# A change to a kernel

A Trainium2 kernel in raw Bass. Each change is traced through the code before it is run; then its result is given, and at the end why.

## The inputs

From the reference program:

~~~python
kernel_name = 'mk_cond_resid_d2_seqx_r4_4a3a72'
~~~

The reference program's inputs, by name, type and shape:

~~~text
x: float32 [32, 64, 512]
cond_2048: float32 [32, 512]
L0_cond_W_ih: float32 [512, 1536]
L0_cond_W_hh: float32 [512, 1536]
L0_cond_b_ih: float32 [1536]
L0_cond_b_hh: float32 [1536]
L1_cond_rms_weight: float32 [512]
L1_cond_Wk: float32 [512, 512]
L1_cond_Wo: float32 [512, 512]
L1_cond_ln_gamma: float32 [512]
L1_cond_ln_beta: float32 [512]
~~~

## The kernel

This version passes the check below.

~~~python
from contextlib import ExitStack
import concourse.bass as bass
from concourse import mybir
F32 = mybir.dt.float32
F32R = mybir.dt.float32r
ALU = mybir.AluOpType
ACT = mybir.ActivationFunctionType
AX = mybir.AxisListType
B, T, D = 32, 64, 512
P = 128
NJ = D // P
G3 = 3 * P
Q = P // B
NQ = T // Q
S = 8
NB = T // S
C = 16
DVE_SHARE = 6
DVE_SQUARES = ((S, S + DVE_SHARE), (0, DVE_SHARE))
EPS = 1e-6
def gru_block_attention(nc, x_rec_d, x_t_d, cond_d, w_ih_d, w_hh_d, b_ih_d, b_hh_d, rms_d, wk_t_d, wo_t_d, gamma_d,
                        beta_d, out):
    ctx = ExitStack()
    with ctx:
        def sb(name, shape, dt=F32):
            return ctx.enter_context(nc.sbuf_tensor(name, shape, dt))
        def pb(name):
            return ctx.enter_context(nc.psum_tensor(name, [P, 512], F32))
        def sem(name):
            return ctx.enter_context(nc.semaphore(name))
        w_hh = sb("w_hh", [P, NJ, 3 * D])
        w_ih_hi = sb("w_ih_hi", [P, NJ, 3 * D], F32R)
        w_ih_lo = sb("w_ih_lo", [P, NJ, 3 * D], F32R)
        wk_t = sb("wk_t", [P, NJ, D])
        wo_t = sb("wo_t", [P, NJ, D])
        b_in = sb("b_in", [P, 3 * D])
        ident = sb("ident", [P, P])
        same_b = sb("same_b", [P, P])
        own_n = sb("own_n", [P, NJ])
        gamma = sb("gamma", [P, P])
        beta = sb("beta", [P, P])
        wq = sb("wq", [P, D])
        wq_rec = sb("wq_rec", [P, P])
        half = sb("half", [P, 2])
        bhh_n = sb("bhh_n", [P, P])
        x_t = sb("x_t", [P, NJ, P])
        xt_hi = sb("xt_hi", [P, NJ, P], F32R)
        xt_lo = sb("xt_lo", [P, NJ, P], F32R)
        gi_tok = sb("gi_tok", [P, 2, G3])
        gi = sb("gi", [P, 2, Q * G3])
        hist = sb("hist", [P, S, P])
        h_t = sb("h_t", [P, P])
        rz, n = sb("rz", [P, 2 * P]), sb("n", [P, P])
        r, z = rz[:, 0:P], rz[:, P:2 * P]
        zh = sb("zh", [P, P])
        x1 = sb("x1", [P, Q, P])
        sums = sb("sums", [P, Q])
        keys_sq, keys_wq = sb("keys_sq", [P, D]), sb("keys_wq", [P, D])
        bs = sb("bs", [P, 2, P])
        h_sum = sb("h_sum", [P, P])
        br_cur, br_turned = sb("br_cur", [P, P]), sb("br_turned", [P, P])
        xb_all = sb("xb_all", [P, T, P])
        cx_all = sb("cx_all", [P, T, P])
        br_all = sb("br_all", [P, NB * P])
        br_t = sb("br_t", [P, NJ, NB * B])
        ones = sb("ones", [2, P])
        scalar_warm = sb("scalar_warm", [P, 1])
        wo_sum = sb("wo_sum", [P, NJ])
        key_ss, key_dot = sb("key_ss", [P, 2]), sb("key_dot", [P, 2])
        key_rms, score = sb("key_rms", [P, 2]), sb("score", [P, 2])
        score_n = sb("score_n", [P, 2, NJ])
        bias_rows = xb_all[0:2, 48:60, :].rearrange("p t u -> p (t u)")
        q_row, q_row_rec = keys_sq[:], keys_wq[:, 0:P]
        end = w_hh[:].rearrange("p k n -> p (k n)")
        att_w = end[:, 0:7 * P].rearrange("p (n u) -> p n u", u=P)
        att_first, att_t = (end[:, c * P:(c + 1) * P] for c in range(7, 9))
        cp = end[:, 10 * P:11 * P]
        squares = end[:, 11 * P:27 * P].rearrange("p (t u) -> p t u", u=P)
        dve_squares = end[:, 27 * P:39 * P].rearrange("p (t u) -> p t u", u=P)
        sumsq, var, dev, rstd, fix = (end[:, 39 * P + c * T:39 * P + (c + 1) * T] for c in range(5))
        small = end[:, 39 * P + 5 * T:]
        last_key = small[:, 0:2]
        last_var, last_rms, neg_max, prob_sum, top_max, denom = (small[:, c:c + 1] for c in range(2, 8))
        top = small[:, 8:10]
        share = small[:, 10:12]
        probs = small[:, 16:16 + NB - 1]
        w_stage = xb_all[:, 0:48, :].rearrange("p t u -> p (t u)").rearrange("p (k n) -> p k n", k=NJ)
        first_tok = cx_all[:, 0:12, :].rearrange("p t u -> p (t u)").rearrange("p (j n) -> p j n", j=NJ)
        gates_ps, keys_ps = pb("gates_ps"), pb("keys_ps")
        gi_ps = [pb("gi_ps0"), pb("gi_ps1")]
        small_ps, third_ps, fourth_ps = pb("small_ps"), pb("third_ps"), pb("fourth_ps")
        bias_ps = [gates_ps, keys_ps, small_ps]
        first_gi_ps = [gi_ps[0], gi_ps[1], third_ps, fourth_ps]
        w_ih_in = [sem(f"w_ih_in{k}") for k in range(NJ)]
        w_hh_in = [sem(f"w_hh_in{k}") for k in range(NJ)]
        bias_in, consts_in, wk_in, wo_in, bhh_in, h0_in = (
            sem("bias_in"), sem("consts_in"), sem("wk_in"), sem("wo_in"), sem("bhh_in"), sem("h0_in"))
        x_t_ready = sem("x_t_ready")
        x_res_ready = sem("x_res_ready")
        gi_first = [sem(f"gi_first{t}") for t in range(Q)]
        gi_moved = [sem("gi_moved0"), sem("gi_moved1")]
        warmed, bias_spread = sem("warmed"), sem("bias_spread")
        bias_made, made = sem("bias_made"), sem("made")
        w_hi_ready, w_lo_ready = sem("w_hi_ready"), sem("w_lo_ready")
        b_in_ready, wq_ready = sem("b_in_ready"), sem("wq_ready")
        x_hi_ready, x_lo_ready = sem("x_hi_ready"), sem("x_lo_ready")
        gi_done, gi_tok_ready = sem("gi_done"), sem("gi_tok_ready")
        gates_ready, ht_ready = sem("gates_ready"), sem("ht_ready")
        seeded = sem("seeded")
        n_pre_ready = [sem("n_pre_ready0"), sem("n_pre_ready1")]
        rz_ready, n_ready = sem("rz_ready"), sem("n_ready")
        rh_ready = sem("rh_ready")
        terms_ready = sem("terms_ready")
        h_ready = sem("h_ready")
        x1_ready, sums_ready, mean_ready, cx_ready = (
            sem("x1_ready"), sem("sums_ready"), sem("mean_ready"), sem("cx_ready"))
        xb_ready, bs_ready = sem("xb_ready"), sem("bs_ready")
        br_ready, turned_ready, br_saved = sem("br_ready"), sem("turned_ready"), sem("br_saved")
        wo_summed, wo_centred, pre_step = sem("wo_summed"), sem("wo_centred"), sem("pre_step")
        keys_ready, key_sq_ready, key_dot_ready, key_var_ready, key_rms_ready = (
            sem("keys_ready"), sem("key_sq_ready"), sem("key_dot_ready"), sem("key_var_ready"), sem("key_rms_ready"))
        last_keys_ready, last_dot_ready, last_sq_ready, last_sums_ready, last_var_ready, last_rms_ready = (
            sem("last_keys_ready"), sem("last_dot_ready"), sem("last_sq_ready"), sem("last_sums_ready"),
            sem("last_var_ready"), sem("last_rms_ready"))
        score_ready, scores_ps_ready, max_ready, probs_ready = (
            sem("score_ready"), sem("scores_ps_ready"), sem("max_ready"), sem("probs_ready"))
        top_step, share_ready, denom_step = sem("top_step"), sem("share_ready"), sem("denom_step")
        att_step, att_t_ready, first_proj_ready, last_proj_ready = (
            sem("att_step"), sem("att_t_ready"), sem("first_proj_ready"), sem("last_proj_ready"))
        cp_step, cp_ready = sem("cp_step"), sem("cp_ready")
        u_dve, u_pool, u_pe = sem("u_dve"), sem("u_pool"), sem("u_pe")
        act_squared, dve_squared = sem("act_squared"), sem("dve_squared")
        var_summed, var_ready, dev_ready, refine_step = (
            sem("var_summed"), sem("var_ready"), sem("dev_ready"), sem("refine_step"))
        scaled, act_scaled, out_pool, out_dve = sem("scaled"), sem("act_scaled"), sem("out_pool"), sem("out_dve")
        out_stored = sem("out_stored")
        def wait(eng, s, value):
            if not (isinstance(value, int) and value <= 0):
                eng.wait_ge(s, value)
        def chunk(w, k, j):
            return w[:, k, :].rearrange("p (g j u) -> p j g u", g=3, j=NJ)[:, j]
        def over_steps(row, steps=Q):
            return row[:, None, :].broadcast_to([P, steps, P])
        u_ps = {2: [gates_ps, third_ps], 3: [gi_ps[0], gi_ps[1], keys_ps, fourth_ps]}
        def u_of(c, t):
            if c == 3 or c == 2 and t < S:
                return u_ps[c][t // Q][:, (t % Q) * P:(t % Q + 1) * P]
            return cx_all[:, c * C + t, :]
        def u_count(c, t):
            if c == 0:
                return u_dve, t // Q + 1
            if c == 3 or c == 2 and t < S:
                return u_pe, (c - 2) * 2 + t // Q + 1
            return u_pool, c + t // S
        block = ctx.enter_context(nc.Block())
        @block.sync
        def _(sp):
            def move_gi(i, s):
                idx, pos = i * S + s + 5, s + 5
                q, j = i * 2 + pos // Q, pos % Q
                slot, tok = (pos // Q) % 2, pos % 2
                wait(sp, gi_tok_ready, idx + 1)
                if j == 0 and not (isinstance(q, int) and q < 2):
                    wait(sp, n_pre_ready[1], (q - 1) * Q)
                sp.dma_start(gi[j * B:(j + 1) * B, slot, :], gi_tok[:, tok, :]).then_inc(gi_moved[tok], 16)
            def move_first_gi(t, j):
                if t == 0:
                    wait(sp, gi_tok_ready, j + 1)
                sp.dma_start(gi[j * B:(j + 1) * B, 0, t * G3:(t + 1) * G3], first_tok[t:P:Q, j, :]
                             ).then_inc(gi_first[t], 16)
            def load_ahead(quad):
                wait(sp, x_lo_ready, quad)
                sp.dma_start(x_t[:], x_t_d[:, bass.ds(quad * NJ, NJ), :]).then_inc(x_t_ready, 16)
            def load_residual(quad):
                wait(sp, xb_ready, quad)
                wait(sp, cx_ready, quad)
                wait(sp, bs_ready, quad)
                sp.dma_start(x1[:], x_rec_d[:, bass.ds(quad * Q, Q), :]).then_inc(x_res_ready, 16)
            def steps(i, first=False, last=False):
                for s in range(S):
                    if first and s == 2:
                        sp.dma_start(wo_t[:], wo_t_d.rearrange("(k p) n -> p k n", p=P)).then_inc(wo_in, 16)
                    if first and s == 5:
                        sp.dma_start(wk_t[:], wk_t_d.rearrange("(k p) n -> p k n", p=P)).then_inc(wk_in, 16)
                    if s % Q == 0 and not last:
                        load_ahead(i * 2 + s // Q + 2)
                    if s % Q == 2:
                        load_residual(i * 2 + s // Q)
                    if not (last and i * S + s + 5 >= T):
                        move_gi(i, s)
            def load_w_ih(k):
                sp.dma_start(w_stage[:, k, :], w_ih_d[k * P:(k + 1) * P, :]).then_inc(w_ih_in[k], 16)
            sp.wait_ge(bias_made, 1)
            sp.dma_start(bias_rows[0:1, :], b_ih_d[None, :]).then_inc(bias_in, 16)
            sp.dma_start(bias_rows[1:2, 0:2 * D], b_hh_d[None, 0:2 * D]).then_inc(bias_in, 16)
            load_ahead(0)
            load_w_ih(0)
            load_w_ih(1)
            sp.dma_start(bhh_n[:], b_hh_d[2 * D:3 * D].rearrange("(j u) -> j u", j=NJ)[:, None, :].broadcast_to(
                [NJ, B, P])).then_inc(bhh_in, 16)
            load_w_ih(2)
            load_w_ih(3)
            load_ahead(1)
            sp.dma_start(hist[:, S - 1, :], cond_d).then_inc(h0_in, 16)
            for k in range(NJ):
                sp.dma_start(w_hh[:, k, :], w_hh_d[k * P:(k + 1) * P, :]).then_inc(w_hh_in[k], 16)
            for t in range(Q):
                for j in range(NJ):
                    move_first_gi(t, j)
                if t == 1:
                    move_gi(0, -1)
            sp.dma_start(q_row.rearrange("p (j u) -> p j u", j=NJ),
                         cond_d.rearrange("(j b) u -> b j u", j=NJ)[1:2].broadcast_to([P, NJ, P])
                         ).then_inc(consts_in, 16)
            sp.dma_start(wq[:], rms_d[None, :].broadcast_to([P, D])).then_inc(consts_in, 16)
            for tile, chunks in ((gamma[:], gamma_d.rearrange("(j u) -> j u", j=NJ)),
                                 (beta[:], beta_d.rearrange("(j u) -> j u", j=NJ)),
                                 (wq_rec[:], rms_d.rearrange("(j u) -> j u", j=NJ)),
                                 (q_row_rec, cond_d.rearrange("(j b) u -> j b u", j=NJ)[:, 1, :])):
                sp.dma_start(tile, chunks[:, None, :].broadcast_to([NJ, B, P])).then_inc(consts_in, 16)
            steps(0, first=True)
            with sp.Fori(1, NB - 1) as i:
                steps(i)
            steps(NB - 1, last=True)
            def store(first, end_):
                sp.dma_start(out[:, first:end_, :], cx_all[:, first:end_, :]).then_inc(out_stored, 16)
            for c in range(NB - 1):
                wait(sp, out_pool, c + 1)
                store(c * S, (c + 1) * S)
            for c in range(2):
                wait(sp, out_dve, c + 1)
                store(T - S + c * Q, T - S + (c + 1) * Q)
            sp.wait_ge(out_stored, 16 * (NB + 1))
        @block.gpsimd
        def _(pool):
            pool.memset(bias_rows[:, 2 * D:], 0.0).then_inc(bias_made, 1)
            pool.memset(ones[:], 1.0).then_inc(bias_made, 1)
            pool.memset(ident[:], 0.0).then_inc(made, 1)
            pool.memset(same_b[:], 0.0).then_inc(made, 1)
            pool.memset(own_n[:], 0.0).then_inc(made, 1)
            pool.memset(half[:], -0.5).then_inc(made, 1)
            pool.memset(key_ss[:], 0.0).then_inc(made, 1)
            pool.memset(key_dot[:], 0.0).then_inc(made, 1)
            pool.wait_ge(made, 6)
            pool.affine_select(out=ident[:], in_=ident[:], compare_op=ALU.not_equal, fill=1.0, base=0,
                               pattern=[[-1, P]], channel_multiplier=1).then_inc(made, 1)
            for g in range(NJ):
                rows = slice(g * B, (g + 1) * B)
                v = same_b[rows, :].rearrange("p (j b) -> p j b", j=NJ)
                pool.wait_ge(made, 7 + 2 * g)
                pool.affine_select(out=v, in_=v, compare_op=ALU.not_equal, fill=1.0, base=0,
                                   pattern=[[0, NJ], [-1, B]], channel_multiplier=1).then_inc(made, 1)
                pool.wait_ge(made, 8 + 2 * g)
                pool.memset(own_n[rows, g:g + 1], 1.0).then_inc(made, 1)
            def quad_work(quad):
                wait(pool, x1_ready, quad + 1)
                pool.tensor_tensor(xb_all[:, bass.ds(quad * Q, Q), :], x1[:], over_steps(beta),
                                   ALU.add).then_inc(xb_ready, 1)
            def save_block(nb):
                wait(pool, turned_ready, nb + 1)
                pool.tensor_copy(br_all[:, bass.ds(nb * P, P)], br_cur[:])
                pool.tensor_copy(br_t[:, :, bass.ds(nb * B, B)],
                                 br_turned[:].rearrange("p (k b) -> p k b", k=NJ)).then_inc(br_saved, 1)
            pool.wait_ge(consts_in, 16 * 6)
            quad_work(0)
            with pool.Fori(1, NB) as i:
                quad_work(i * 2 - 1)
                save_block(i - 1)
                quad_work(i * 2)
            pool.wait_ge(key_var_ready, 1)
            pool.tensor_tensor(key_rms[:], key_ss[:], half[:], ALU.pow).then_inc(key_rms_ready, 1)
            quad_work(NQ - 1)
            pool.wait_ge(last_var_ready, 1)
            pool.tensor_tensor(last_rms, last_var, half[:, 0:1], ALU.pow).then_inc(last_rms_ready, 1)
            pool.wait_ge(cp_ready, 1)
            for c in (2, 3, 5):
                v = cx_all[:, c * S:(c + 1) * S, :]
                pool.tensor_tensor(v, v, over_steps(cp, S), ALU.add).then_inc(u_pool, 1)
            for c in range(NB - 1):
                pool.wait_ge(scaled, c + 1)
                v = cx_all[:, c * S:(c + 1) * S, :]
                pool.tensor_tensor(v, v, xb_all[:, c * S:(c + 1) * S, :], ALU.add).then_inc(out_pool, 1)
        @block.scalar
        def _(act):
            def split_x(quad):
                wait(act, x_t_ready, (quad + 1) * 16)
                wait(act, gi_done, quad * Q)
                act.activation(xt_hi[:], x_t[:], ACT.Copy).then_inc(x_hi_ready, 1)
            act.wait_ge(bias_made, 2)
            act.activation(scalar_warm[0:2, :], ones[:, 0:1], ACT.Sigmoid).then_inc(warmed, 1)
            split_x(0)
            for k in range(NJ):
                act.wait_ge(w_ih_in[k], 16)
                act.activation(w_ih_hi[:, k, :], w_stage[:, k, :], ACT.Copy).then_inc(w_hi_ready, 1)
                if k == 0:
                    for g in range(3):
                        act.wait_ge(bias_spread, g + 1)
                        act.activation(b_in[:, g * D:(g + 1) * D], bias_ps[g][:], ACT.Copy).then_inc(b_in_ready, 1)
            split_x(1)
            act.wait_ge(bhh_in, 16)
            def seed_n():
                act.activation(gates_ps[:, 2 * P:G3], bhh_n[:], ACT.Copy).then_inc(seeded, 1)
            def seed_rz(i, s, t):
                if isinstance(t, int) and t < Q:
                    wait(act, gi_first[t], NJ * 16)
                elif s % Q == 0:
                    for tok in range(2):
                        wait(act, gi_moved[tok], (i * 2 + s // Q) * 32)
                first = (s % Q) * G3
                act.activation(gates_ps[:, 0:2 * P], gi[:, (s // Q) % 2, first:first + 2 * P], ACT.Copy
                               ).then_inc(seeded, 1)
            def square_keys(group):
                rows = slice(0, (4 - group) * B)
                act.wait_ge(keys_ready, group + 1)
                act.activation(keys_sq[rows, :], gi_ps[group][rows, :], ACT.Square,
                               accum_out=key_ss[rows, group:group + 1]).then_inc(key_sq_ready, 1)
            def step(i, s, last=False):
                t = i * S + s
                wait(act, gates_ready, t + 1)
                act.activation(rz[:], gates_ps[:, 0:2 * P], ACT.Sigmoid).then_inc(rz_ready, 1)
                if not (last and s == S - 1):
                    wait(act, rh_ready, t + 1)
                    seed_n()
                for number, c in enumerate((slice(0, B), slice(B, P))):
                    wait(act, n_pre_ready[number], t + 1)
                    act.activation(n[:, c], n[:, c], ACT.Tanh).then_inc(n_ready, 1)
                if not (last and s == S - 1):
                    seed_rz(i, s + 1, t + 1)
                if s % Q == 2 and not last:
                    split_x(i * 2 + s // Q + 2)
                if last and s in (4, 6):
                    square_keys(s // 2 - 2)
            seed_n()
            seed_rz(0, 0, 0)
            for s in range(S):
                step(0, s)
            with act.Fori(1, NB - 1) as i:
                for s in range(S):
                    step(i, s)
            for s in range(S):
                step(NB - 1, s, last=True)
            act.wait_ge(max_ready, 1)
            act.activation(probs, fourth_ps[:, 0:NB - 1], ACT.Exp, bias=neg_max[:, 0:1],
                           accum_out=prob_sum).then_inc(probs_ready, 1)
            act.wait_ge(x1_ready, NQ)
            for t in range(Q):
                ins = act.activation(keys_sq[:, t * P:(t + 1) * P], x1[:, t, :], ACT.Copy, accum_out=sums[:, t:t + 1])
            ins.then_inc(sums_ready, 1)
            act.wait_ge(last_dot_ready, 1)
            act.wait_ge(sums_ready, NQ)
            act.activation(keys_sq[:, 0:P], keys_ps[:, 0:P], ACT.Square, accum_out=last_key[:, 0:1]
                           ).then_inc(last_sq_ready, 1)
            act.wait_ge(top_step, 4)
            act.activation(share, top, ACT.Exp).then_inc(share_ready, 1)
            act.wait_ge(share_ready, 1)
            act.activation(scalar_warm[:], prob_sum, ACT.Sqrt).then_inc(warmed, 1)
            def square(c, first, end_):
                for t in range(first, end_):
                    if t == first or t % Q == 0:
                        act.wait_ge(*u_count(c, t))
                    if c and t == first:
                        act.wait_ge(act_squared, c)
                    ins = act.activation(squares[:, t, :], u_of(c, t), ACT.Square,
                                         accum_out=sumsq[:, c * C + t:c * C + t + 1])
                if end_ == C:
                    ins.then_inc(act_squared, 1)
            def deviation(c):
                act.wait_ge(var_ready, c + 1)
                act.activation(dev[:, c * C:(c + 1) * C], var[:, c * C:(c + 1) * C], ACT.Sqrt).then_inc(dev_ready, 1)
            def divide(c, first, end_):
                act.wait_ge(refine_step, 5 * c + 5)
                for t in range(first, end_):
                    ins = act.activation(cx_all[:, c * C + t, :], u_of(c, t), ACT.Identity,
                                         scale=rstd[:, c * C + t:c * C + t + 1])
                    if t % Q == Q - 1:
                        ins.then_inc(act_scaled, 1)
            square(0, 0, DVE_SQUARES[0][0])
            square(0, DVE_SQUARES[0][1], C)
            square(1, DVE_SQUARES[1][1], S)
            deviation(0)
            square(1, S, C)
            square(2, 0, 4)
            deviation(1)
            square(2, 4, C)
            square(3, 0, 4)
            deviation(2)
            square(3, 4, C)
            divide(2, S, S + Q)
            deviation(3)
            divide(2, S + Q, C)
            divide(3, S, C)
        @block.tensor
        def _(pe):
            def gi_chunk(idx, pos, quad):
                tok, j = pos % 2, pos % Q
                if j == 0:
                    wait(pe, x_lo_ready, quad + 1)
                wait(pe, gi_tok_ready, idx - 1)
                for k in range(NJ):
                    for a, w in ((xt_hi, w_ih_hi), (xt_hi, w_ih_lo), (xt_lo, w_ih_hi)):
                        mm = pe.matmul(gi_ps[tok][:, 0:G3], a[:, k, :], chunk(w, k, j),
                                       start=(k == 0 and a is xt_hi and w is w_ih_hi),
                                       stop=(k == NJ - 1 and a is xt_lo))
                mm.then_inc(gi_done, 1)
            def keys(group, part):
                if part == 0:
                    pe.wait_ge(gi_tok_ready, T - 1 + group)
                    pe.wait_ge(wk_in, 16)
                    pe.wait_ge(br_saved, (4, NB - 1)[group])
                rows = slice(0, (4 - group) * B)
                for k in range(part * 2, part * 2 + 2):
                    mm = pe.matmul(gi_ps[group][rows, :], br_t[:, k, group * P:group * P + (4 - group) * B],
                                   wk_t[:, k, :], start=(k == 0), stop=(k == NJ - 1))
                if part == 1:
                    mm.then_inc(keys_ready, 1)
            def quad_mean(quad):
                wait(pe, sums_ready, quad + 1)
                wait(pe, cx_ready, quad)
                pe.matmul(small_ps[:, 0:Q], same_b[:], sums[:], start=True, stop=True).then_inc(mean_ready, 1)
            def step(i, s, first=False, last=False):
                t = i * S + s
                wait(pe, seeded, t * 2 + 2)
                for k in range(NJ):
                    if k < 3:
                        wait(pe, ht_ready, t * 3 + k + 1)
                    if first and s == 0:
                        pe.wait_ge(w_hh_in[k], 16)
                    for j in range(NJ):
                        mm = pe.matmul(gates_ps[j * B:(j + 1) * B, 0:G3], h_t[:, k * B:(k + 1) * B],
                                       chunk(w_hh, k, j), start=False, stop=(k == NJ - 1), skip_group_check=True)
                mm.then_inc(gates_ready, 1)
                if not (last and t + 5 >= T):
                    gi_chunk(t + 5, s + 5, i * 2 + (s + 5) // Q)
                if last and 3 <= s < S - 1:
                    keys((s - 3) // 2, (s - 3) % 2)
                if s % Q == 0 and not (first and s == 0):
                    quad_mean(i * 2 + s // Q - 1)
            pe.wait_ge(bias_made, 2)
            pe.wait_ge(bias_in, 32)
            for g in range(3):
                pe.matmul(bias_ps[g][:], ones[:], bias_rows[:, g * D:(g + 1) * D], start=True, stop=True
                          ).then_inc(bias_spread, 1)
            pe.wait_ge(x_lo_ready, 1)
            for k in range(NJ):
                pe.wait_ge(w_hi_ready, k + 1)
                for j in range(NJ):
                    for a, w in ((xt_hi, w_ih_hi), (xt_lo, w_ih_hi)):
                        pe.matmul(first_gi_ps[j][:, 0:G3], a[:, k, :], chunk(w, k, j), start=(k == 0 and a is xt_hi),
                                  stop=False)
                pe.wait_ge(w_lo_ready, k + 1)
                for j in range(NJ):
                    mm = pe.matmul(first_gi_ps[j][:, 0:G3], xt_hi[:, k, :], chunk(w_ih_lo, k, j), start=False,
                                   stop=(k == NJ - 1))
                    if k == NJ - 1:
                        mm.then_inc(gi_done, 1)
            pe.wait_ge(made, 6 + 1 + 2 * NJ)
            gi_chunk(Q, Q, 1)
            for s in range(S):
                step(0, s, first=True)
            with pe.Fori(1, NB - 1) as i:
                for s in range(S):
                    step(i, s)
            for s in range(S):
                step(NB - 1, s, last=True)
            pe.wait_ge(score_ready, 1)
            pe.matmul(fourth_ps[:, 0:NB], same_b[:], score_n[:].rearrange("p h n -> p (h n)"),
                      start=True, stop=True).then_inc(scores_ps_ready, 1)
            def recurrence_layout(dst, stationary, w, ks=range(NJ)):
                for k in ks:
                    for j in range(NJ):
                        mm = pe.matmul(dst[j * B:(j + 1) * B, 0:P], stationary[:, k * B:(k + 1) * B],
                                       w[:, k, j * P:(j + 1) * P], start=(k == 0), stop=(k == NJ - 1))
                return mm
            for _ in range(12):
                pe.matmul(third_ps[:, 0:G3], xt_hi[:, 0, :], w_ih_hi[:, 0, 0:G3], start=True, stop=True)
            pe.wait_ge(turned_ready, NB)
            recurrence_layout(keys_ps, br_turned, wk_t).then_inc(last_keys_ready, 1)
            pe.wait_ge(wo_centred, 2)
            recurrence_layout(gates_ps, br_turned, wo_t, (0, 1))
            quad_mean(NQ - 1)
            pe.wait_ge(last_dot_ready, 1)
            pe.wait_ge(last_sq_ready, 1)
            pe.matmul(third_ps[:, 0:2], same_b[:], last_key, start=True, stop=True).then_inc(last_sums_ready, 1)
            recurrence_layout(gates_ps, br_turned, wo_t, (2, 3)).then_inc(last_proj_ready, 1)
            pe.wait_ge(att_t_ready, 1)
            recurrence_layout(gi_ps[0], att_t, wo_t).then_inc(first_proj_ready, 1)
            def add_cp(c, number):
                bank, first_step = u_ps[c][number], c * C + number * Q
                pe.matmul(bank[:], ident[:], cx_all[:, first_step:first_step + Q, :], start=True, stop=False)
                pe.matmul(bank[:], ident[:], over_steps(cp), start=False, stop=True).then_inc(u_pe, 1)
            def spread_var(c):
                pe.wait_ge(act_squared, c + 1)
                if c < 2:
                    pe.wait_ge(dve_squared, (c + 1) * DVE_SHARE)
                wait(pe, var_ready, c)
                pe.matmul(small_ps[:, c * C:(c + 1) * C], same_b[:], sumsq[:, c * C:(c + 1) * C], start=True, stop=True
                          ).then_inc(var_summed, 1)
            pe.wait_ge(cx_ready, NQ)
            pe.wait_ge(cp_ready, 1)
            add_cp(2, 0)
            add_cp(2, 1)
            spread_var(0)
            add_cp(3, 0)
            spread_var(1)
            for number in range(1, Q):
                add_cp(3, number)
            spread_var(2)
            spread_var(3)
        @block.vector
        def _(dve):
            def split_x(quad):
                wait(dve, x_hi_ready, quad + 1)
                dve.tensor_tensor(xt_lo[:], x_t[:], xt_hi[:].bitcast(F32), ALU.subtract).then_inc(x_lo_ready, 1)
            def keep_gi(idx, pos):
                tok, j = pos % 2, pos % Q
                first = isinstance(idx, int) and idx < Q
                bank, dst = (first_gi_ps[j], first_tok[:, j, :]) if first else (gi_ps[tok], gi_tok[:, tok, :])
                wait(dve, gi_done, idx + 1)
                if not first:
                    wait(dve, gi_moved[tok], (idx - tok - Q) * 8)
                dve.tensor_tensor(dst.rearrange("p (g u) -> p g u", g=3),
                                  bank[:, 0:G3].rearrange("p (g u) -> p g u", g=3),
                                  b_in[:].rearrange("p (g j u) -> p j g u", g=3, j=NJ)[:, j],
                                  ALU.add).then_inc(gi_tok_ready, 1)
            parts = (slice(0, B), slice(B, 2 * B), slice(2 * B, P))
            first, rest = parts[0], slice(B, P)
            def take_n(number):
                c = parts[number]
                dve.scalar_tensor_tensor(out=n[:, c], in0=z[:, c], scalar=1.0, in1=n[:, c],
                                         op0=ALU.subtract, op1=ALU.mult).then_inc(terms_ready, 1)
            def add_terms(t, s, number):
                wait(dve, terms_ready, t * 5 + 3 + number)
                c = parts[number]
                dve.tensor_tensor(hist[:, s, c], zh[:, c], n[:, c], ALU.subtract).then_inc(h_ready, 1)
            def turn_state(t, s, number):
                wait(dve, h_ready, t * 3 + 1 + number)
                c = parts[number]
                dve.transpose(h_t[:, c], hist[:, s, c]).then_inc(ht_ready, 1)
            def quad_sum(slot, quad):
                wait(dve, x_res_ready, (quad + 1) * 16)
                wait(dve, xb_ready, quad)
                wait(dve, h_ready, quad * (3 * Q) + 3 * Q)
                dve.tensor_tensor(x1[:], hist[:, Q * slot:Q * slot + Q, :], x1[:], ALU.add
                                  ).then_inc(x1_ready, 1)
            def quad_partial_sums(quad):
                wait(dve, x1_ready, quad + 1)
                dve.tensor_reduce(sums[:], x1[:], AX.X, ALU.add).then_inc(sums_ready, 1)
            def quad_centre(quad):
                wait(dve, mean_ready, quad + 1)
                dve.scalar_tensor_tensor(out=cx_all[:, bass.ds(quad * Q, Q), :],
                                         in0=small_ps[:, 0:Q, None].broadcast_to([P, Q, P]),
                                         scalar=-1.0 / D, in1=x1[:], op0=ALU.mult, op1=ALU.add
                                         ).then_inc(cx_ready, 1)
            def quad_steps_sum(slot):
                dve.tensor_reduce(bs[:, slot, :], x1[:].rearrange("p t u -> p u t"), AX.X, ALU.add
                                  ).then_inc(bs_ready, 1)
            def block_sum(nb):
                wait(dve, bs_ready, nb * 2 + 2)
                dve.tensor_tensor(br_cur[:], bs[:, 0, :], bs[:, 1, :], ALU.add).then_inc(br_ready, 1)
                wait(dve, br_ready, nb + 1)
                dve.transpose(br_turned[:], br_cur[:]).then_inc(turned_ready, 1)
            def keys_dot(group):
                rows = slice(0, (4 - group) * B)
                dve.wait_ge(key_sq_ready, group + 1)
                wait(dve, key_dot_ready, group)
                dve.tensor_tensor_reduce(keys_wq[rows, :], gi_ps[group][rows, :], wq[rows, :], 1.0, 0.0, ALU.mult,
                                         ALU.add, key_dot[rows, group:group + 1]).then_inc(key_dot_ready, 1)
            def sum_ahead():
                dve.wait_ge(x_res_ready, NQ * 16)
                dve.tensor_reduce(bs[:, 1, :], x1[:].rearrange("p t u -> p u t"), AX.X, ALU.add).then_inc(pre_step, 1)
                dve.wait_ge(h_ready, 3 * T - 3)
                dve.tensor_reduce(h_sum[:], hist[:, Q:S - 1, :].rearrange("p t u -> p u t"), AX.X, ALU.add
                                  ).then_inc(pre_step, 1)
                keys_dot(1)
                dve.wait_ge(pre_step, 2)
                dve.tensor_tensor(bs[:, 1, :], bs[:, 1, :], h_sum[:], ALU.add).then_inc(pre_step, 1)
                dve.tensor_scalar(key_ss[:], key_ss[:], 1.0 / D, EPS, ALU.mult, ALU.add).then_inc(key_var_ready, 1)
                dve.wait_ge(pre_step, 3)
                dve.tensor_tensor(bs[:, 1, :], bs[:, 1, :], bs[:, 0, :], ALU.add).then_inc(pre_step, 1)
                dve.wait_ge(br_saved, NB - 1)
                dve.wait_ge(pre_step, 4)
            def score_keys():
                dve.wait_ge(key_rms_ready, 1)
                dve.wait_ge(key_dot_ready, 2)
                dve.tensor_tensor(score[:], key_dot[:], key_rms[:], ALU.mult).then_inc(key_dot_ready, 1)
                dve.wait_ge(key_dot_ready, 3)
                dve.tensor_tensor(score_n[:], score[:, :, None].broadcast_to([P, 2, NJ]),
                                  own_n[:, None, :].broadcast_to([P, 2, NJ]), ALU.mult).then_inc(score_ready, 1)
            def step(i, s, peeled=False, last=False):
                t = i * S + s
                slot, tt = s // Q, s % Q
                quad = i * 2 + slot
                wait(dve, rz_ready, t + 1)
                dve.tensor_tensor(r, gates_ps[:, 2 * P:G3], r, ALU.mult).then_inc(rh_ready, 1)
                before = hist[:, (s - 1) % S, :]
                dve.tensor_tensor(zh[:, first], z[:, first], before[:, first], ALU.mult).then_inc(terms_ready, 1)
                wait(dve, rh_ready, t + 1)
                for number, c in enumerate((first, rest)):
                    dve.tensor_tensor(n[:, c], r[:, c], gi[:, slot, tt * G3 + 2 * P:(tt + 1) * G3][:, c], ALU.add
                                      ).then_inc(n_pre_ready[number], 1)
                dve.tensor_tensor(zh[:, rest], z[:, rest], before[:, rest], ALU.mult).then_inc(terms_ready, 1)
                turned = not (last and s == S - 1)
                wait(dve, n_ready, t * 2 + 1)
                take_n(0)
                add_terms(t, s, 0)
                if turned:
                    turn_state(t, s, 0)
                wait(dve, n_ready, t * 2 + 2)
                take_n(1)
                take_n(2)
                add_terms(t, s, 1)
                add_terms(t, s, 2)
                if not turned:
                    return
                turn_state(t, s, 1)
                turn_state(t, s, 2)
                if not (last and t + 5 >= T):
                    keep_gi(t + 5, s + 5)
                if tt == 2 and not last:
                    split_x(quad + 2)
                if peeled and s < 3:
                    return
                done = (s + 1) // Q - 1
                dslot, dquad = done % 2, i * 2 + done
                if (s + 1) % Q == 0:
                    quad_sum(dslot, dquad)
                    quad_partial_sums(dquad)
                if (s + 1) % Q == 1:
                    quad_centre(dquad)
                if (s + 1) % Q == 2:
                    quad_steps_sum(dslot)
                if (s + 1) % Q == 3 and dslot == 1:
                    block_sum(i - 1)
                if last and s == 4:
                    keys_dot(0)
                if last and s == 6:
                    sum_ahead()
                    score_keys()
            def split_w(k):
                dve.wait_ge(w_hi_ready, k + 1)
                dve.tensor_tensor(w_ih_lo[:, k, :], w_stage[:, k, :], w_ih_hi[:, k, :].bitcast(F32),
                                  ALU.subtract).then_inc(w_lo_ready, 1)
            split_x(0)
            for k in range(NJ):
                split_w(k)
            dve.wait_ge(b_in_ready, 3)
            dve.wait_ge(h0_in, 16)
            for c in parts:
                dve.transpose(h_t[:, c], hist[:, S - 1, c]).then_inc(ht_ready, 1)
            for idx in range(Q):
                keep_gi(idx, idx)
            split_x(1)
            keep_gi(Q, Q)
            for s in range(S):
                step(0, s, peeled=True)
                if s == 2:
                    dve.wait_ge(consts_in, 16 * 6)
                    dve.tensor_tensor(wq[:], wq[:], q_row, ALU.mult).then_inc(wq_ready, 1)
                    dve.tensor_tensor(wq_rec[:], wq_rec[:], q_row_rec, ALU.mult).then_inc(wq_ready, 1)
                if s in (4, 5):
                    dve.wait_ge(wo_in, 16)
                    ks = slice((s - 4) * 2, (s - 4) * 2 + 2)
                    dve.tensor_reduce(wo_sum[:, ks], wo_t[:, ks, :], AX.X, ALU.add).then_inc(wo_summed, 1)
                if s in (6, 7):
                    dve.wait_ge(wo_summed, 2)
                    ks = slice((s - 6) * 2, (s - 6) * 2 + 2)
                    dve.scalar_tensor_tensor(out=wo_t[:, ks, :], in0=wo_sum[:, ks, None].broadcast_to([P, 2, D]),
                                             scalar=-1.0 / D, in1=wo_t[:, ks, :], op0=ALU.mult, op1=ALU.add
                                             ).then_inc(wo_centred, 1)
            with dve.Fori(1, NB - 1) as i:
                for s in range(S):
                    step(i, s)
            for s in range(S):
                step(NB - 1, s, last=True)
            dve.wait_ge(h_ready, 3 * T)
            dve.tensor_tensor(br_cur[:], bs[:, 1, :], hist[:, S - 1, :], ALU.add).then_inc(br_ready, 1)
            dve.wait_ge(br_ready, NB)
            dve.transpose(br_turned[:], br_cur[:]).then_inc(turned_ready, 1)
            dve.wait_ge(scores_ps_ready, 1)
            dve.tensor_reduce(top[:, 0:1], fourth_ps[:, 0:NB - 1], AX.X, ALU.max).then_inc(top_step, 1)
            dve.tensor_reduce(neg_max, fourth_ps[:, 0:NB - 1], AX.X, ALU.max, negate=True).then_inc(max_ready, 1)
            quad_sum(1, NQ - 1)
            dve.wait_ge(probs_ready, 1)
            dve.tensor_tensor(att_w, br_all[:, 0:(NB - 1) * P].rearrange("p (n u) -> p n u", u=P),
                              probs[:, :, None].broadcast_to([P, NB - 1, P]), ALU.mult).then_inc(att_step, 1)
            dve.wait_ge(wq_ready, 2)
            dve.wait_ge(last_keys_ready, 1)
            dve.tensor_tensor_reduce(keys_wq[:, 0:P], keys_ps[:, 0:P], wq_rec[:], 1.0, 0.0, ALU.mult, ALU.add,
                                     last_key[:, 1:2]).then_inc(last_dot_ready, 1)
            dve.wait_ge(att_step, 1)
            dve.tensor_reduce(att_first, att_w.rearrange("p n u -> p u n"), AX.X, ALU.add).then_inc(att_step, 1)
            dve.wait_ge(last_sums_ready, 1)
            dve.tensor_scalar(last_var, third_ps[:, 0:1], 1.0 / D, EPS, ALU.mult, ALU.add
                              ).then_inc(last_var_ready, 1)
            dve.wait_ge(att_step, 2)
            dve.transpose(att_t, att_first).then_inc(att_t_ready, 1)
            quad_centre(NQ - 1)
            dve.wait_ge(last_rms_ready, 1)
            dve.tensor_tensor(top[:, 1:2], third_ps[:, 1:2], last_rms, ALU.mult).then_inc(top_step, 1)
            dve.wait_ge(top_step, 2)
            dve.tensor_reduce(top_max, top, AX.X, ALU.max).then_inc(top_step, 1)
            dve.wait_ge(top_step, 3)
            dve.tensor_scalar(top, top, top_max[:, 0:1], None, ALU.subtract).then_inc(top_step, 1)
            dve.wait_ge(share_ready, 1)
            dve.wait_ge(last_proj_ready, 1)
            dve.tensor_scalar(cp, gates_ps[:, 0:P], share[:, 1:2], None, ALU.mult).then_inc(cp_step, 1)
            dve.scalar_tensor_tensor(out=denom, in0=prob_sum, scalar=share[:, 0:1], in1=share[:, 1:2],
                                     op0=ALU.mult, op1=ALU.add).then_inc(denom_step, 1)
            dve.wait_ge(first_proj_ready, 1)
            dve.wait_ge(cp_step, 1)
            dve.scalar_tensor_tensor(out=cp, in0=gi_ps[0][:, 0:P], scalar=share[:, 0:1], in1=cp,
                                     op0=ALU.mult, op1=ALU.add).then_inc(cp_step, 1)
            dve.wait_ge(denom_step, 1)
            dve.reciprocal(denom, denom).then_inc(denom_step, 1)
            dve.wait_ge(cp_step, 2)
            dve.wait_ge(denom_step, 2)
            dve.tensor_scalar(cp, cp, denom[:, 0:1], None, ALU.mult).then_inc(cp_ready, 1)
            def dve_square(c, first, end_):
                dve.wait_ge(*u_count(c, end_ - 1))
                for t in range(first, end_):
                    dve.tensor_tensor_reduce(dve_squares[:, c * DVE_SHARE + t - DVE_SQUARES[c][0], :], u_of(c, t),
                                             u_of(c, t), 1.0, 0.0, ALU.mult, ALU.add,
                                             sumsq[:, c * C + t:c * C + t + 1]).then_inc(dve_squared, 1)
            def refine(c, part):
                steps = slice(c * C, (c + 1) * C)
                v, r, f = var[:, steps], rstd[:, steps], fix[:, steps]
                if part == 0:
                    dve.wait_ge(var_summed, c + 1)
                    dve.tensor_scalar(v, small_ps[:, steps], 1.0 / D, EPS, ALU.mult, ALU.add).then_inc(var_ready, 1)
                    return
                if part == 1:
                    dve.wait_ge(dev_ready, c + 1)
                    ins = dve.reciprocal(r, dev[:, steps])
                else:
                    dve.wait_ge(refine_step, 5 * c + part - 1)
                    if part == 2:
                        ins = dve.tensor_tensor(f, v, r, ALU.mult)
                    if part == 3:
                        ins = dve.tensor_tensor(f, f, r, ALU.mult)
                    if part == 4:
                        ins = dve.tensor_scalar(f, f, -0.5, 1.5, ALU.mult, ALU.add)
                    if part == 5:
                        ins = dve.tensor_tensor(r, r, f, ALU.mult)
                ins.then_inc(refine_step, 1)
            def scale(c):
                dve.wait_ge(refine_step, 5 * c + 5)
                for t in range(C if c < 2 else S):
                    ins = dve.scalar_tensor_tensor(out=cx_all[:, c * C + t, :], in0=u_of(c, t),
                                                   scalar=rstd[:, c * C + t:c * C + t + 1], in1=gamma[:],
                                                   op0=ALU.mult, op1=ALU.mult)
                    if t % S == S - 1:
                        ins.then_inc(scaled, 1)
                    if c < 2 and t == 7:
                        refine(c + 1, 0)
                    if c < 2 and t > 10:
                        refine(c + 1, t - 10)
                    if c == 2 and t == 5:
                        refine(3, 0)
            def times_gamma(first_step, number):
                dve.wait_ge(act_scaled, number)
                v = cx_all[:, first_step:first_step + Q, :]
                return dve.tensor_tensor(v, v, over_steps(gamma), ALU.mult)
            def add_cp(first):
                v = cx_all[:, first:first + Q, :]
                dve.tensor_tensor(v, v, over_steps(cp), ALU.add).then_inc(u_dve, 1)
            dve.wait_ge(cp_ready, 1)
            for first in range(0, C, Q):
                add_cp(first)
            dve_square(0, *DVE_SQUARES[0])
            dve_square(1, 0, DVE_SHARE // 2)
            refine(0, 0)
            dve_square(1, DVE_SHARE // 2, DVE_SHARE)
            for part in range(1, 6):
                refine(0, part)
            for c in range(3):
                scale(c)
            refine(3, 1)
            times_gamma(2 * C + S, 1)
            refine(3, 2)
            refine(3, 3)
            times_gamma(2 * C + S + Q, 2).then_inc(scaled, 1)
            refine(3, 4)
            refine(3, 5)
            scale(3)
            dve.wait_ge(xb_ready, NQ)
            for number, first_step in enumerate((T - S, T - Q)):
                steps = slice(first_step, first_step + Q)
                v = cx_all[:, steps, :]
                times_gamma(first_step, number + 3).then_inc(scaled, 1)
                dve.wait_ge(scaled, NB + number)
                dve.tensor_tensor(v, v, xb_all[:, steps, :], ALU.add).then_inc(out_dve, 1)
def kernel(**inputs):
    import numpy as _np
    import concourse.bacc as _bacc
    from concourse import mybir as _mybir
    from concourse.bass_utils import run_bass_kernel_spmd as _run
    nc = _bacc.Bacc("TRN2", target_bir_lowering=False, num_devices=1)
    x, cond = inputs["x"], inputs["cond_2048"]
    laid_out = {
        "x_rec": x.reshape(B, T, NJ, P).transpose(2, 0, 1, 3).reshape(P, T, P),
        "x_t": x.reshape(B, NQ, Q, NJ, P).transpose(4, 1, 3, 0, 2).reshape(P, NQ * NJ, P),
        "cond": cond.reshape(B, NJ, P).transpose(1, 0, 2).reshape(P, P),
        "w_ih": inputs["L0_cond_W_ih"], "w_hh": inputs["L0_cond_W_hh"],
        "b_ih": inputs["L0_cond_b_ih"], "b_hh": inputs["L0_cond_b_hh"], "rms_weight": inputs["L1_cond_rms_weight"],
        "wk_t": inputs["L1_cond_Wk"].transpose(1, 0), "wo_t": inputs["L1_cond_Wo"].transpose(1, 0),
        "gamma": inputs["L1_cond_ln_gamma"], "beta": inputs["L1_cond_ln_beta"],
    }
    for name in ("w_hh", "wk_t", "wo_t"):
        w = laid_out[name]
        laid_out[name] = w.reshape(NJ, NJ, B, w.shape[1]).transpose(1, 0, 2, 3).reshape(w.shape)
    arrays, args = {}, []
    for name, a in laid_out.items():
        a = _np.ascontiguousarray(a)
        arrays[f"in_{name}_dram"] = a
        args.append(nc.dram_tensor(f"in_{name}_dram", a.shape, _mybir.dt.from_np(a.dtype), kind="ExternalInput").ap())
    args.append(nc.dram_tensor("out_dram", (P, T, P), F32, kind="ExternalOutput").ap())
    gru_block_attention(nc, *args)
    r = _run(nc, [arrays], core_ids=[0])
    got = r.results[0]["out_dram"].reshape(NJ, B, T, P)
    return _np.ascontiguousarray(got.transpose(1, 2, 0, 3)).reshape(B, T, D)
~~~

## The check

Each version is built for the chip and then run in the instruction-level simulator with its race detector on. The run must end, and the outputs must be finite and agree with the reference within bounds. A version can fail by a data race, a semaphore race, a deadlock, NaN or inf, wrong values, a read of memory that it has not written, or a refusal by the build. The simulator fills memory that was never written with NaN and refuses most reads of bytes that still belong to an earlier tile.

## Change 1, to the kernel above

~~~diff
--- before.py
+++ after.py
@@ -108,7 +108,7 @@
         gates_ready, ht_ready = sem("gates_ready"), sem("ht_ready")
         seeded = sem("seeded")
         n_pre_ready = [sem("n_pre_ready0"), sem("n_pre_ready1")]
-        rz_ready, n_ready = sem("rz_ready"), sem("n_ready")
+        r_ready, z_ready, n_ready = sem("r_ready"), sem("z_ready"), sem("n_ready")
         rh_ready = sem("rh_ready")
         terms_ready = sem("terms_ready")
         h_ready = sem("h_ready")
@@ -317,7 +317,8 @@
             def step(i, s, last=False):
                 t = i * S + s
                 wait(act, gates_ready, t + 1)
-                act.activation(rz[:], gates_ps[:, 0:2 * P], ACT.Sigmoid).then_inc(rz_ready, 1)
+                act.activation(r, gates_ps[:, 0:P], ACT.Sigmoid).then_inc(r_ready, 1)
+                act.activation(z, gates_ps[:, P:2 * P], ACT.Sigmoid).then_inc(z_ready, 1)
                 if not (last and s == S - 1):
                     wait(act, rh_ready, t + 1)
                     seed_n()
@@ -590,14 +591,15 @@
                 t = i * S + s
                 slot, tt = s // Q, s % Q
                 quad = i * 2 + slot
-                wait(dve, rz_ready, t + 1)
+                wait(dve, r_ready, t + 1)
                 dve.tensor_tensor(r, gates_ps[:, 2 * P:G3], r, ALU.mult).then_inc(rh_ready, 1)
                 before = hist[:, (s - 1) % S, :]
-                dve.tensor_tensor(zh[:, first], z[:, first], before[:, first], ALU.mult).then_inc(terms_ready, 1)
                 wait(dve, rh_ready, t + 1)
                 for number, c in enumerate((first, rest)):
                     dve.tensor_tensor(n[:, c], r[:, c], gi[:, slot, tt * G3 + 2 * P:(tt + 1) * G3][:, c], ALU.add
                                       ).then_inc(n_pre_ready[number], 1)
+                wait(dve, z_ready, t + 1)
+                dve.tensor_tensor(zh[:, first], z[:, first], before[:, first], ALU.mult).then_inc(terms_ready, 1)
                 dve.tensor_tensor(zh[:, rest], z[:, rest], before[:, rest], ALU.mult).then_inc(terms_ready, 1)
                 turned = not (last and s == S - 1)
                 wait(dve, n_ready, t * 2 + 1)
~~~

### Trace

1. Hunks in order.
 - Hunk 1: the semaphore `rz_ready` is dropped and `r_ready`, `z_ready` are allocated.
 - Hunk 2 (ACT `step`): one Sigmoid over `gates_ps[:, 0:2 * P]` becomes two, columns 0–127 into `r` and 128–255 into `z`, each with its own increment.
 - Hunk 3 (DVE `step`): the first wait becomes `r_ready >= t + 1`. The `zh[:, first]` multiply moves below the two `n` additions and behind a new `z_ready` wait.

2. Names and operands. `r, z = rz[:, 0:P], rz[:, P:2 * P]` are [128, 128] fp32 SBUF views, the shape of each PSUM slice. The new semaphores are used only in the ACT and DVE streams, and no printed line still names `rz_ready`. Starts fall at 0 and 512 bytes, so they are aligned to the element. Nothing here is refused on shape or space.

3. Counts. ACT increments each of `r_ready` and `z_ready` once per step, for 64 steps. At t = 0 DVE waits for 1; at the middle trip i = 3, s = 4 (t = 28) it waits for 29; at t = 63 for 64. Each semaphore has one incrementing engine, so no other increment can meet the wait.

4. Is the `terms_ready` count upset by the move? Per step there are still five increments: `zh[:, first]`, `zh[:, rest]`, then `take_n` 0, 1 and 2. `add_terms` waits for `t * 5 + 3 + number`; at t = 0 the value 3 comes after both `zh` writes and `take_n(0)`. The order within the first two matters to nobody else, so this closes.

5. Could the engines wait on each other? ACT issues r, then z, then waits on `rh_ready` for `seed_n`. DVE needs only `r_ready` for `rh`, and z stands ahead of that ACT wait. Tanh needs `n_pre_ready`, which DVE increments before its `z_ready` wait. No cycle forms, at the last step either, where `seed_n` is skipped.

6. SBUF hazards on `rz`. DVE overwrites `r` in place after `r_ready`, while ACT may be writing `z`; those are columns 0–127 and 128–255, disjoint. DVE reads `z` only after `z_ready >= t + 1`. At the next step ACT rewrites `z` after `gates_ready >= t + 2`, which needs `ht_ready`, which needs `h_ready`, which follows `take_n` and `zh`. These accesses are ordered.

7. PSUM: what else reads `gates_ps` while ACT's second Sigmoid does? `pb` makes each tensor [128, 512] fp32, which is 2 KiB per partition: `gates_ps` is exactly one bank. ACT's z reads `gates_ps[:, P:2 * P]`, all 128 partitions. DVE's `dve.tensor_tensor(r, gates_ps[:, 2 * P:G3], r, ALU.mult)` reads columns 256–383 of the same bank, all four quadrants.

8. Is there an order between those two reads? DVE's last wait is `wait(dve, r_ready, t + 1)`, raised when the first Sigmoid completes. The z Sigmoid comes behind it in ACT's queue with no wait between, so it starts about when DVE is released. `z_ready` is awaited only after the `rh` multiply and the `n` additions. In the other direction, ACT's `rh_ready` wait stands after z. Neither read waits for the other, at any step from t = 0.

9. Do disjoint columns, or both being reads, excuse it? The Trainium skill's page "PSUM — Partial Sum Buffer" says two engines in one bank and quadrant at once collide even when both only read, and even in disjoint columns, with an error and mostly wrong data for the readers. Before the change, one Sigmoid covered both gates, and `rz_ready` placed DVE's read after all of ACT's reading. That order is gone.

10. Remaining places. `seed_n` and `seed_rz` write `gates_ps` after `rh_ready`, so both stay clear of DVE's read. PE's next matmuls wait for `seeded >= t * 2 + 2`, whose increments follow z in ACT's FIFO. At the end, PE's projection into `gates_ps` follows `turned_ready >= NB`, which descends from `z_ready` at t = 63. These hold.

11. Weighing. The arithmetic, counts and SBUF order survive; the fault found is the pair of unordered reads of the `gates_ps` bank by ACT and DVE, first met at t = 0 and repeated on every step. On the likely timing they overlap directly, and no line orders them on any schedule. The forecast is a PSUM bank conflict reported by the race detector; the residual doubt is whether the detector reports two reads.

Verdict before the run: it fails with a data race (chance of passing: 13 in 100).

### Result

The version failed with a data race.

~~~text
PsumBankConflict: PSUM bank conflict (core 0): DVE READ(gates_ps) and the earlier Activation READ(gates_ps) both use PSUM bank 0, partitions 0-31, and nothing orders them: the earlier instruction is Activation instruction #14 and engine DVE is only synchronized with Activation instructions through #13.
Prior Instruction I-389 : ACT Activation out=[dt.float32@rz_set+128:[[256, 128], [1, 128]]] in=[dt.float32@gates_ps_set+128:[[512, 128], [1, 128]], 0, 1, 0] func=ActivationFunctionType.Sigmoid  update:S[z_ready]++1
Current Instruction I-1920 : DVE TensorTensor wait:S[r_ready]>=1 out=[dt.float32@rz_set:[[256, 128], [1, 128]]] in=[dt.float32@gates_ps_set+256:[[512, 128], [1, 128]], dt.float32@rz_set:[[256, 128], [1, 128]]] op=AluOpType.mult  update:S[rh_ready]++1
~~~

## Trying a fix

Step 8 found it: Activation #14, the `z` Sigmoid I-389, is unordered with DVE I-1920, which waits only `r_ready` >= 1; both read bank 0. A repair must keep the `z` read behind `rh_ready`, on the last step too, because DVE's later `n` additions leave PSUM alone.

~~~diff
--- before.py
+++ after.py
@@ -319,7 +319,7 @@
                 wait(act, gates_ready, t + 1)
                 act.activation(r, gates_ps[:, 0:P], ACT.Sigmoid).then_inc(r_ready, 1)
+                wait(act, rh_ready, t + 1)
                 act.activation(z, gates_ps[:, P:2 * P], ACT.Sigmoid).then_inc(z_ready, 1)
                 if not (last and s == S - 1):
-                    wait(act, rh_ready, t + 1)
                     seed_n()
                 for number, c in enumerate((slice(0, B), slice(B, P))):
@@ -327,4 +327,5 @@
                     act.activation(n[:, c], n[:, c], ACT.Tanh).then_inc(n_ready, 1)
                 if not (last and s == S - 1):
+                    wait(act, z_ready, t + 1)
                     seed_rz(i, s + 1, t + 1)
                 if s % Q == 2 and not last:
~~~

DVE's PSUM read now completes before `z` reads the bank, at t = 63 too. DVE needs only `r_ready` before raising `rh_ready`, so no cycle forms. The early `n_pre_ready` no longer implies that the `z` read is over, so a `z_ready` wait now precedes the overwrite by `seed_rz`. Both counts reach t + 1 once per step. The `zh` and `take_n` reads still follow `z_ready`. The remaining risk is a second conflict that the stop at t = 0 hid. Chance of passing: 93 in 100.

The patched version passed the check.

The pass confirms that with `z` behind `rh_ready` no conflict remains on the simulated run; the patched version was not run on a chip. It cures the fault and keeps the split. The order behind `rh_ready` is one repair, not the only one, as the try's "must" has it: a `z_ready` wait on DVE before the `rh` multiply would also order the two reads, but it would take back most of the split. It gives up the overlap of the `z` Sigmoid with DVE's `rh` multiply, and keeps the one with the `n` additions. The added `z_ready` wait before `seed_rz` was not tested alone, so its need is not proven.

## Why change 1 failed

The PSUM page of the Trainium skill decides the case: two engines may not use one bank and quadrant at once, reads and disjoint columns included. Before the change, one Sigmoid read both gates and raised `rz_ready` on completion, so all of ACT's gate reading preceded DVE's read.

A chip would be harmed where the reads overlap: the page measured a `PSUM_COLLISION` error and mostly wrong data for colliding readers. This kernel's overlap on a chip is not run.

The trace in hindsight. The forecast was right, by the true cause. Steps 7 to 9 decided it: one bank, no wait between the reads, and a rule that covers two reads in different columns. The counts hold on recounting: 64 increments each of `r_ready` and `z_ready`, waits of 1, 29 and 64 at t = 0, 28 and 63, and five `terms_ready` increments per step. In step 10 the `t` of `seeded >= t * 2 + 2` is PE's own step; counted from the ACT step t whose `z` read comes before, the next matmuls wait for 2t + 4, so the order that the step states holds. The doubt left in step 11, whether the detector reports two reads, is settled: it does. The failing run stopped at its first report, so it did not test steps 5 and 10. The patched version ran to the end without deadlock or conflict, but with ACT's order changed and one wait added, so it does not test those steps exactly as written.

To carry over. When one PSUM read is split into two instructions with separate semaphores, check that any other engine touching that bank and quadrant is ordered against every piece, by a wait on one side or the other, even if both only read and the columns differ.
